# A change to a kernel

A Trainium2 kernel in raw Bass. Each change is traced through the code before it is run; then its result is given, and at the end why.

## The inputs

The reference program's inputs, by name, type and shape:

~~~text
L0_attn_x: float32 [2, 1024, 128]
L0_attn_Wq: float32 [128, 128]
L0_attn_Wk: float32 [128, 128]
L0_attn_Wv: float32 [128, 128]
L0_attn_Wo: float32 [128, 128]
L0_attn_W_down_kv: float32 [128, 32]
L0_attn_W_up_k: float32 [32, 128]
L0_attn_W_up_v: float32 [32, 128]
L0_ffn_router_w: float32 [160, 128]
L0_ffn_expert_bias: float32 [160]
L0_ffn_w_gate: float32 [160, 64, 128]
L0_ffn_w_down: float32 [160, 128, 64]
L0_ffn_w_gate_shared: float32 [64, 128]
L0_ffn_w_down_shared: float32 [128, 64]
L1_attn_M_init: float32 [128, 128]
L1_attn_eta_w: float32 [128]
L1_attn_eta_b: float32 [1]
L1_attn_alpha_w: float32 [128]
L1_attn_alpha_b: float32 [1]
L1_attn_gate_w: float32 [128]
L1_attn_gate_b: float32 [1]
L1_attn_vg_w1: float32 [128, 128]
L1_attn_vg_w2: float32 [128, 128]
L1_ffn_gate_w: float32 [8, 128]
L1_ffn_w13_weight: float32 [8, 512, 128]
L1_ffn_w2_weight: float32 [8, 128, 256]
~~~

## The kernel

This version passes the check below. Parts that the changes do not touch are left out, as marked.

~~~python
from contextlib import ExitStack
import concourse.bass as bass
import numpy as np
from concourse import mybir
F32 = mybir.dt.float32
BF16 = mybir.dt.bfloat16
F32R = mybir.dt.float32r
I32 = mybir.dt.int32
ALU = mybir.AluOpType
ACT = mybir.ActivationFunctionType
AX = mybir.AxisListType
P = 128
B, S, D = 2, 1024, 128
T = B * S
NT = T // P
G = 4
GW = T // G
TPG = NT // G
H, HD = 16, 8
NH = B * H
QT = S // P
# ... lines 22 to 27 left out
NE, EI, TOPK = 160, 64, 8
MT_N = NE * EI // P
ROUTED = 2.5
CB = 4
ZB = 4
CH = 64
NCH = S // CH
MAX_LR, MIN_DECAY, MAX_NORM, NORM_EPS = 0.2, 0.5, 30.0, 1e-5
# ... lines 36 to 43 left out
class Link:
    def __init__(self, eng, sem):
        self.eng, self.sem, self.n, self.turn = eng, sem, 0, 0
    def sign(self, ins):
        ins.then_inc(self.sem, 1)
        self.n += 1
        return ins
    def wait(self):
        self.eng.wait_ge(self.sem, self.n + self.turn)
# ... lines 53 to 58 left out
def build(nc, a, out):
    with ExitStack() as ctx:
        def sb(name, shape, dt=F32):
            return ctx.enter_context(nc.sbuf_tensor(name, shape, dt))
        def sem(name):
            return ctx.enter_context(nc.semaphore(name))
# ... lines 65 to 69 left out
        bank67 = ctx.enter_context(nc.psum_tensor("bank67", [P, 1024], F32))
        wide = [bank01, bank23, bank45, bank67]
        def bank(n):
            return wide[n // 2][:, (n % 2) * 512:(n % 2) * 512 + 512]
# ... lines 74 to 79 left out
        ident = sb("ident", [P, P])
        half = sb("half", [P, NT])
# ... lines 82 to 84 left out
        wo = sb("wo", [P, D])
# ... lines 86 to 91 left out
        late_f = big[:, 2 * S + 4 * P:3 * S]
# ... lines 93 to 101 left out
        k_stack = [[sb(f"k_stack{s}{u}", [P, S], BF16) for u in range(2)] for s in range(2)]
# ... lines 103 to 122 left out
        evac = [sb(f"evac{u}", [P, GW]) for u in range(2)]
# ... lines 124 to 129 left out
        oT = big[:, 0:T]
# ... lines 131 to 139 stand in the diff
        rest = [ring[:, (2 * g + 1) * S:(2 * g + 1) * S + TPG * NE].rearrange("p (t e) -> p t e", t=TPG) for g in range(G)]
        top = sb("top", [P, NT, 8])
        top_sum = sb("top_sum", [P, NT])
        early_table = sb("early_table", [P, 1])
        top_inv = sb("top_inv", [P, NT])
        cT_first = xn[:, :, :].rearrange("p t d -> p (t d)")
        cT_last = fold[0:NE - P, :, :].rearrange("p a b -> p (a b)")
        cb = [ring[:, u * T:(u + 1) * T] for u in range(CB)]
# ... lines 148 to 161 left out
        def ffn_parts(u, j):
# ... lines 163 to 168 stand in the diff
        accT = big[:, 0:T]
# ... lines 170 to 172 left out
        vg1T = sb("vg1T", [P, D])
# ... lines 174 to 179 stand in the diff
        vg2_cat = sb("vg2_cat", [P, 2 * D])
# ... lines 181 to 188 left out
        steps = sb("steps", [P, NCH, B, 3])
# ... lines 190 to 193 left out
        m_sq = sb("m_sq", [P, B, D])
        m_norm = sb("m_norm", [P, 4, B])
        out_sum = [sb(f"out_sum{b}", [P, CH]) for b in range(B)]
        memT = big[:, 3 * T:4 * T]
        def across(ap, n):
            return bass.AP(ap.tensor, ap.offset, [list(ap.ap[0]), [0, n]])
# ... lines 200 to 216 left out
        earlier = sb("earlier", [P, 4, 4])
# ... lines 218 to 240 left out
        xnT_ready = sem("xnT_ready")
# ... lines 242 to 272 left out
        pv_done = sem("pv_done")
# ... lines 274 to 279 left out
        s_clamped = corner_done
# ... lines 281 to 287 stand in the diff
        oT_psum = sem("oT_psum")
        oT_ready = sem("oT_ready")
        y_psum = sem("y_psum")
        x_ready = sem("x_ready")
# ... lines 292 to 327 left out
        side_ready = sem("side_ready")
        state_ready = [sem(f"state_ready{b}") for b in range(B)]
# ... lines 330 to 333 left out
        scale_ready = sem("scale_ready")
# ... lines 335 to 338 left out
        rows_ready = sem("rows_ready")
        norm_psum = sem("norm_psum")
# ... lines 341 to 344 left out
        shared_psum = sem("shared_psum")
        shared_act = sem("shared_act")
        logit_psum = sem("logit_psum")
        xh_ready = sem("xh_ready")
        bias_ready = sem("bias_ready")
        scaled_ready = sem("scaled_ready")
        gate_ready = sem("gate_ready")
        combine_ready = sem("combine_ready")
# ... lines 353 to 359 stand in the diff
        w_split = sem("w_split")
        hh_ready = sem("hh_ready")
        hl_ready = sem("hl_ready")
        moe_zero = sem("moe_zero")
# ... lines 364 to 367 left out
        hid_ready = sem("hid_ready")
# ... lines 369 to 388 left out
        def _(sp):
            for g in range(G):
                ts = slice(g * TPG, (g + 1) * TPG)
# ... lines 392 to 396 left out
                             (b_router[:], bass.AP(a["b_router"].tensor, 0, [[0, P], [1, NE]]))):
# ... lines 398 to 492 left out
            def load_rows(m, u, h):
                sp.dma_start(cb[u][:, h * S:(h + 1) * S], bass.AP(c_dram.tensor, m * (2 * T) + h * S, [[0, EI], [T, 2], [1, S]]))\
                    .then_inc((cb_early, cb_loaded)[h][u], 16)
            def load_rows2(e, u):
                for h in range(2):
                    sp.dma_start(cb[u][:, h * S:(h + 1) * S], bass.AP(c2_dram.tensor, e * T + h * S, [[0, P], [1, S]]))\
                        .then_inc(cb_loaded[2 * u + h], 16)
            sp.wait_ge(w_saved[0], 16 + NH // 2 * 16)
            sp.wait_ge(w_saved[1], 16 + NH // 2 * 32)
            for u in range(CB):
# ... lines 503 to 516 stand in the diff
                    load_rows(u, u, h)
            with sp.Fori(0, MT_N // CB - 1) as i:
# ... lines 519 to 539 left out
            for g in range(G):
                ts = slice(g * TPG, (g + 1) * TPG)
                sp.wait_ge(x_ready, G * 3 + g + 1)
                sp.dma_start(x_dram(out)[:, ts, :], x[:, ts, :]).then_inc(stored, 16)
            sp.wait_ge(stored, 16 * G)
        @block.gpsimd
        def _(pool):
            link = Link(pool, pool_link)
            link(pool.memset(ident[:], 0.0))
            pool.affine_select(out=ident[:], in_=ident[:], compare_op=ALU.not_equal, fill=1.0, base=0,
                               pattern=[[-1, P]], channel_multiplier=1).then_inc(consts, 1)
            pool.iota(time, [[1, S]], base=-(S // 2), channel_multiplier=0).then_inc(table, 1)
            pool.iota(diagonal, [[1, P]], base=0, channel_multiplier=-1).then_inc(table, 1)
# ... lines 553 to 558 stand in the diff
                link.sign(pool.memset(v_cur[u][:, :, HD:HD + 1], 1.0))
            link(pool.memset(head_ones[:], 1.0))
# ... lines 561 to 565 left out
            def norm(k):
                for g in range(G):
                    ts = slice(g * TPG, (g + 1) * TPG)
                    pool.wait_ge(var_ready, G * k + g + 1)
                    link(pool.tensor_scalar(rstd[:, ts], mv[:, ts, 1], EPS, None, ALU.add))
                    pool.tensor_tensor(rstd[:, ts], rstd[:, ts], half[:, ts], ALU.pow).then_inc(rstd_ready, 1)
            norm(0)
            def late_part(k):
                g, s_ = 2 + k // 4, k % 4
                part, cols = late_parts[k], slice(g % 2 * GW, (g % 2 + 1) * GW)
# ... lines 576 to 631 left out
            def fast_products(i, u):
                pool.wait_ge(pv_done, i * (2 * QT) + ((u + 1) * QT + RING))
# ... lines 634 to 653 left out
            for u in range(2):
# ... lines 655 to 669 stand in the diff
            pool.sem_inc(moe_zero, 1)
            link(pool.memset(earlier[:], 0.0))
            for i in range(4):
                if i < 3:
                    link.sign(pool.memset(earlier[:, i, i + 1:4], 1.0))
                link.sign(pool.memset(needed[:, i:i + 1], 2.0 - i))
            for e in range(NE2):
                link.sign(pool.memset(order8[:, e:e + 1], float(NE2 - e)))
            link.wait()
# ... lines 679 to 682 left out
            link.wait()
# ... lines 684 to 694 left out
            for h in range(2):
                ts = slice(h * NT // 2, (h + 1) * NT // 2)
# ... lines 697 to 704 left out
            for g in range(G):
                cols = slice(g * GW, (g + 1) * GW)
# ... lines 707 to 709 left out
        def _(act):
# ... lines 711 to 718 left out
            def norm(k, follow):
                for g in range(G):
                    n = G * k + g
                    act.wait_ge(xnT_psum, n + 1)
                    cols = slice(g * GW, (g + 1) * GW)
                    act.activation(xnT[:, cols], bank(n % 2), ACT.Copy).then_inc(xnT_ready, 1)
                    if g:
                        follow(g - 1)
            def high_x(g, k=3):
                cols = slice(g * GW, (g + 1) * GW)
# ... lines 729 to 800 left out
            with act.Else():
# ... lines 802 to 807 left out
                act.sem_inc(prT_ready, CREDIT)
                with act.Fori(0, NH // 2) as i:
                    for c in range(2 * QT + 1):
# ... lines 811 to 817 left out
                        if c >= 1:
# ... lines 819 to 821 left out
                            act.activation(prT[(c - 1) % 2], wide[2][:], ACT.Copy).then_inc(prT_ready, 1)
            for g in range(G):
                act.wait_ge(oT_psum, g + 1)
                act.activation(oT[:, g * GW:(g + 1) * GW], bank(g % 2), ACT.Copy).then_inc(oT_ready, 1)
            act.activation(early_table[:], half[:, 0:1], ACT.Sigmoid)
            def take_logits(g):
                act.wait_ge(logit_psum, g + 1)
# ... lines 829 to 858 stand in the diff
                ready(act, weighted, n - 1)
                act.wait_ge(done, n + CREDIT)
                act.activation(hh[(c - 1) % 2][:], hidden, ACT.Copy).then_inc(split, 1)
            with act.Fori(0, MT_N // 2) as i:
                for c in range(2 * G):
                    n = i * (2 * G) + c
                    ready(act, z_psum, n)
                    act.activation(bank(4 + c % ZB), bank(4 + c % ZB), ACT.Silu).then_inc(silu_ready, 1)
                    high_part(n, c, bank(4 + (c - 1) % ZB), hid_ready, down_done, hh_ready)
            high_part(MT_N * G, 0, bank(4 + ZB - 1), hid_ready, down_done, hh_ready)
            for g in range(G):
                act.wait_ge(acc_done, 1)
                act.activation(accT[:, g * GW:(g + 1) * GW], bank(g), ACT.Copy).then_inc(accT_ready, 1)
            act.wait_ge(fold_psum, 1)
            link(act.activation(vg2_cat[:, 0:D], vg2T[:], ACT.Copy, scale=1.0 / CH))
            act.activation(vg2_cat[:, D:2 * D], bank(2)[:, 0:D], ACT.Copy, scale=1.0 / CH).then_inc(fold_ready, 1)
            for b in range(B):
                act.activation(state[b][:, D:2 * D], bank(2)[:, D:2 * D], ACT.Copy).then_inc(fold_ready, 1)
# ... lines 877 to 879 left out
            act.activation(half_rows, bank(4)[0:2 * B * NCH, 0:D], ACT.Copy).then_inc(km_ready, 1)
            act.wait_ge(gate_psum, 1)
            act.activation(by_chunk[:, 0, :], bank(4)[:, 0:B * NCH], ACT.Sigmoid, bias=b_tok[:, 2:3]).then_inc(gate_row, 1)
            act.wait_ge(steps_ready, 1)
            for b in range(B):
                act.activation(kept[b], state[b][:], ACT.Copy, scale=steps[:, 0, b, 0:1]).then_inc(side_ready, 1)
            for n in range(NCH):
                act.wait_ge(scale_ready, n + 1)
# ... lines 888 to 891 left out
                if n < NCH - 1:
                    act.wait_ge(state_ready[0], n + 1)
                    act.activation(m_sq[:, 0, :], state[0][:, 0:D], ACT.Square, accum_out=m_norm[:, 0, 0:1]).then_inc(side_ready, 1)
                for b in range(B):
# ... lines 896 to 902 stand in the diff
            act.activation(exp8, soft[:], ACT.Exp).then_inc(exp2_ready, 1)
            high_x(G - 1)
            act.sem_inc(silu2_ready, CREDIT)
            for g in range(G):
                ready(act, gate_z, g)
                act.activation(gated[g], bank(2 * (g % 2)), ACT.Silu).then_inc(silu2_ready, 1)
                ready(act, up_z, g)
                act.activation(first_up[g], bank(2 * (g % 2) + 1), ACT.Copy).then_inc(first_taken, 1)
            for c in range(2):
                ready(act, gate_z, G + c)
                act.activation(act_out[c], bank(4 + 2 * c), ACT.Silu).then_inc(silu2_ready, 1)
            for g in range(G):
                act.wait_ge(c2T_psum, g + 1)
                ins = act.activation(cb[0][:, g * GW:(g + 1) * GW], bank(g), ACT.Copy)
                if g % 2:
                    ins.then_inc(cb_loaded[g // 2], 16)
            act.sem_inc(hh2_ready, CREDIT)
            def take_c2T(h):
                act.wait_ge(c2T_psum, G + h + 1)
                act.activation(c2T[:, h * S:(h + 1) * S], wide[h][0:NE2, :], ACT.Copy).then_inc(c2T_ready, 1)
# ... lines 923 to 947 left out
        def _(pe):
            pe.wait_ge(consts, 1)
            def norm(k, read_group=None, spares=0):
                for g in range(G):
                    n = G * k + g
                    if g >= 2:
                        pe.wait_ge(xnT_ready, n - 1)
                    for _ in range(spares if g else 0):
                        pe.matmul(bank(n % 2), hh[0][:, 0:P], hh[0][:], start=True, stop=True)
                    pe.wait_ge(xn_ready, n + 1)
                    for t in range(TPG):
                        ins = pe.transpose(bank(n % 2)[:, t * P:(t + 1) * P], xn[:, g * TPG + t, :], ident[:])
                    ins.then_inc(xnT_psum, 1)
                    if read_group and g:
                        read_group(g - 1)
                if read_group:
                    read_group(G - 1)
            def spare(n, count):
                for _ in range(count):
                    pe.matmul(bank(n), xh[:, 0:P], xh[:, 0:GW], start=True, stop=True)
# ... lines 968 to 981 left out
            def products_of(g):
                cols = xnT[:, g * GW:(g + 1) * GW]
# ... lines 984 to 989 left out
                pe.matmul(bank(2 + g % 2), wq[:], cols, start=True, stop=True).then_inc(q_psum, 1)
                pe.matmul(bank(4 + g % 2), a_up[:, 0:D], cols, start=True, stop=True).then_inc(k_psum, 1)
# ... lines 992 to 1007 left out
            pe.matmul(bank(6)[0:1, 0:G], ones[:, 0:1], qk_sums[:], start=True, stop=True).then_inc(bound_psum, 1)
            pe.wait_ge(bound_part, 1)
# ... lines 1010 to 1015 stand in the diff
                    pe.wait_ge(oT_ready, g - 1)
                for t in range(TPG):
                    ins = pe.transpose(bank(g % 2)[:, t * P:(t + 1) * P],
                                       o_heads[:, q0 + t, 1 + b * H:1 + (b + 1) * H, :].rearrange("p n d -> p (n d)"), ident[:])
# ... lines 1020 to 1023 left out
            with pe.If(fast == 1):
                pe.sem_inc(first_half, CREDIT)
                pe.sem_inc(whole, CREDIT)
                pe.sem_inc(pv_done, RING)
# ... lines 1028 to 1080 left out
                body(NH // 2 - 1, 0, True)
                turn_heads(0)
# ... lines 1083 to 1088 stand in the diff
                pe.sem_inc(o_psum, CREDIT)
                with pe.Fori(0, NH // 2) as i:
                    for c in range(2 * QT + 2):
# ... lines 1092 to 1107 left out
                        if c >= 2:
# ... lines 1109 to 1111 left out
                            ready(pe, prT_ready, n)
                            free(pe, o_ready, n)
                            for k in range(QT):
                                ins = pe.matmul(bank(6 + c % 2)[:, 0:HD], prT[c % 2][:, k * P:(k + 1) * P],
                                                v_cur[u][:, k, 0:HD], start=(k == 0), stop=(k == QT - 1))
# ... lines 1117 to 1132 stand in the diff
            projection(2)
            projection(3)
# ... lines 1135 to 1139 left out
            def router_logits(g):
                pe.wait_ge(xnT_ready, G + g + 1)
                for t in range(TPG):
                    ins = pe.matmul(logits1(g)[:, t // 2, t % 2 * NE:(t % 2 + 1) * NE], xnT[:, (g * TPG + t) * P:(g * TPG + t + 1) * P],
                                    w_router[:], start=False, stop=True, skip_group_check=True)
                ins.then_inc(logit_psum, 1)
                if g < G - 2:
                    pe.wait_ge(gate_ready, g + 1)
                    router_biases(g + 2)
            pe.wait_ge(bias_ready, 1)
# ... lines 1150 to 1181 stand in the diff
            def three(out_, w, x_, stop, start=True):
                for k, (i, j) in enumerate(((0, 0), (1, 0), (0, 1))):
                    ins = pe.matmul(out_, w[i], x_[j], start=start and k == 0, stop=stop and k == 2,
                                    skip_group_check=not start)
# ... lines 1186 to 1189 left out
            def down_high(done_step, w, n, ready_high, opens=False):
                ready(pe, ready_high, n)
                for k, part in enumerate(w):
                    ins = pe.matmul(bank(done_step % G), part, hh[done_step % 2][:], start=opens and k == 0, stop=False,
                                    skip_group_check=True)
# ... lines 1195 to 1199 left out
            with pe.Fori(0, MT_N // CB) as i:
                for c in range(turn_):
                    n, u, g = i * turn_ + c, c // G, c % G
# ... lines 1203 to 1215 stand in the diff
                for t in range(TPG):
                    ins = pe.transpose(bank(4 + g)[:, t * P:(t + 1) * P], accT[:, g * GW + t * P:g * GW + (t + 1) * P], ident[:])
# ... lines 1218 to 1221 left out
            def half_sums(h):
# ... lines 1223 to 1226 left out
                    ins = pe.matmul(bank(4)[0:2 * B * NCH, 0:D], by_half[:, t, :], xn[:, t, :], start=(t == 0), stop=(t == NT - 1))
# ... lines 1228 to 1234 stand in the diff
                pe.matmul(bank(2 + g % 2)[0:2, :], w_tok[:, 0:2], xnT[:, g * GW:(g + 1) * GW], start=True, stop=True).then_inc(tok_psum, 1)
            spare(1, 14)
            norm(2, token_scalars)
# ... lines 1238 to 1244 left out
            pe.transpose(bank(5)[:, 0:2 * C2], half_rows, ident[0:2 * C2, 0:2 * C2]).then_inc(km_psum, 1)
            spare(7, 2)
            pe.wait_ge(km_ready, 2)
            pe.matmul(bank(4)[:, 0:B * NCH], across(w_tok[:, 2:3], P), k_mean[:], start=True, stop=True).then_inc(gate_psum, 1)
            spare(7, 6)
            pe.wait_ge(steps_ready, 1)
            pe.wait_ge(fold_ready, 1 + B)
            for n in range(NCH):
# ... lines 1253 to 1265 stand in the diff
                    if n:
                        pe.wait_ge(out_taken[b], n)
                    pe.matmul(bank(4 + b)[:, 0:CH], state[b][:, 0:D], chunk[b], start=True, stop=True)
                spare(7, 2)
# ... lines 1270 to 1283 left out
            def router_logits2(g):
                pe.wait_ge(xnT_ready, 3 * G + g + 1)
# ... lines 1286 to 1295 left out
            for g in range(G):
                cols = slice(g * GW, (g + 1) * GW)
# ... lines 1298 to 1304 left out
            for c in range(2):
                cols = slice(c * GW, (c + 1) * GW)
# ... lines 1307 to 1323 left out
            def ffn_step(i, c, last):
# ... lines 1325 to 1328 left out
                cols = slice(g * GW, (g + 1) * GW)
# ... lines 1330 to 1338 left out
                if ahead:
                    free(pe, gated_ready, n + G)
                    three(bank(5 + 2 * (c % 2)), ffn_parts(u, 1), (xh[:, cols], xl[:, cols]), True).then_inc(up_z, 1)
# ... lines 1342 to 1355 left out
            for g in range(G):
                pe.wait_ge(accT2_ready, g + 1)
                for t in range(TPG):
                    ins = pe.transpose(bank(4 + g)[:, t * P:(t + 1) * P], accT[:, g * GW + t * P:g * GW + (t + 1) * P], ident[:])
                ins.then_inc(acc2_psum, 1)
# ... lines 1361 to 1370 stand in the diff
                            dve.wait_ge(x_ready, G * (k - 1) + g + 1)
                        for t in tiles:
                            link.sign(dve.bn_stats(stats[:, t, :], x[:, t, :]))
                        link.wait()
                        for t in tiles:
                            ins = dve.bn_aggr(mv[:, t, :], stats[:, t, :])
                            if t < tiles[-1]:
                                link.sign(ins)
                        link.wait()
                        ins.then_inc(var_ready, 1)
                    if g >= 1:
                        tiles = range((g - 1) * TPG, g * TPG)
                        dve.wait_ge(rstd_ready, G * k + g)
                        for t in tiles:
                            ins = dve.tensor_scalar(xn[:, t, :], x[:, t, :], mv[:, t, 0:1], rstd[:, t:t + 1], ALU.subtract, ALU.mult)
                            if t < tiles[-1]:
                                link.sign(ins)
                        link.wait()
                        ins.then_inc(xn_ready, 1)
            def low_x(k, g):
                cols = slice(g * GW, (g + 1) * GW)
# ... lines 1392 to 1456 left out
            with dve.If(fast == 1):
# ... lines 1458 to 1472 left out
                def finish(n, u, part):
# ... lines 1474 to 1481 left out
                    else:
                        flink.wait()
                        for h in range(2):
                            inv = o_inv[:, u, h:QT:2]
# ... lines 1486 to 1515 left out
            with dve.Else():
# ... lines 1517 to 1521 left out
                with dve.Fori(0, NH // 2) as i:
                    per_turn = 2 * QT * 4
                    slink.turn = i * per_turn
                    for c in range(2 * QT + 2):
# ... lines 1526 to 1536 left out
                        if c >= 2:
                            n, u, q = i * (2 * QT) + (c - 2), (c - 2) // QT, (c - 2) % QT
                            ready(dve, exp_ready, n)
                            slink(dve.reciprocal(row[:, c % 2, 3:4], row[:, c % 2, 2:3]))
                            ready(dve, o_psum, n)
                            o_tile = o_heads[:, q, :, :].rearrange("p n d -> p (n d)")
                            dve.tensor_scalar(o_tile[:, bass.ds((i * 2 + (u + 1)) * HD, HD)], bank(6 + c % 2)[:, 0:HD],
                                              row[:, c % 2, 3:4], None, ALU.mult).then_inc(o_ready, 1)
# ... lines 1545 to 1556 stand in the diff
                dve.wait_ge(gate_ready, g + 1)
                for t in tiles:
                    link.sign(dve.max(top[:, t, :], gates[:, t, :]))
                link.wait()
                left = rest[g]
                for t in tiles:
                    link.sign(dve.match_replace(left[:, t % TPG, :], top[:, t, :], gates[:, t, :], -1.0))
                link(dve.tensor_reduce(top_sum[:, ts], top[:, ts, :], AX.X, ALU.add))
# ... lines 1565 to 1577 stand in the diff
                ready(dve, high_ready, n - 1)
                dve.wait_ge(done, n + (1 + CREDIT))
                dve.tensor_tensor(hl[(c - 1) % 2][:], hidden, hh[(c - 1) % 2][:].bitcast(F32), ALU.subtract).then_inc(split, 1)
            with dve.Fori(0, MT_N // CB) as i:
                for c in range(CB * G):
                    n, u, g = i * (CB * G) + c, c // G, c % G
                    if g % 2 == 0:
                        dve.wait_ge((cb_early, cb_loaded)[g // 2][u], i * 16 + 16)
                    ready(dve, silu_ready, n)
# ... lines 1587 to 1598 stand in the diff
                if h == 0:
                    dve.wait_ge(halves_zero, 1)
                for half_ in range(2):
                    ins = dve.tensor_scalar(half_column(half_, 0, ts.start, ts.stop), inv_norm[half_ * CH:(half_ + 1) * CH, ts],
# ... lines 1603 to 1605 left out
                link.wait()
                ins.then_inc(by_half_ready, 1)
            def chunk_sums(g):
                dve.wait_ge(tok_ready, g + 1)
                dve.tensor_reduce(tok_sum[:, g * GW // CH:(g + 1) * GW // CH],
                                  tok_rows[:, g * GW:(g + 1) * GW].rearrange("p (c t) -> p c t", t=CH), AX.X, ALU.add).then_inc(tok_sums, 1)
# ... lines 1612 to 1632 left out
            def take_out(n):
                for b in range(B):
                    dve.wait_ge(side_ready, B + 5 * n + (2 if n < NCH - 1 else 1) + b)
                    dve.scalar_tensor_tensor(memT[:, b * S + n * CH:b * S + (n + 1) * CH], bank(4 + b)[:, 0:CH], m_norm[:, 3, b:b + 1],
                                             out_sum[b][:], ALU.mult, ALU.add).then_inc(out_taken[b], 1)
            for n in range(NCH):
                dve.wait_ge(norm_psum, n + 1)
                dve.tensor_copy(m_norm[:, 1, :], bank(6)[:, 256:256 + B]).then_inc(norm_sq, 1)
                if n:
                    take_out(n - 1)
                for b in range(B):
                    dve.wait_ge(old_psum[b], n + 1)
                    dve.wait_ge(side_ready, 5 * n + b + 1)
                    link.sign(dve.scalar_tensor_tensor(kept[b], bank(2 + b)[:, 0:2 * D], steps[:, n, b, 1:2], kept[b], ALU.mult, ALU.add))
                    if b == 0:
                        dve.wait_ge(norm_ready, n + 1)
# ... lines 1649 to 1658 stand in the diff
                    for b in range(B):
                        link.sign(dve.tensor_scalar(kept[b], kept[b], m_norm[:, 3, b:b + 1], None, ALU.mult))
# ... lines 1661 to 1671 stand in the diff
                dve.wait_ge(mem_psum, g + 1)
                dve.tensor_tensor(x[:, ts, :], x[:, ts, :], bank(g).rearrange("p (t d) -> p t d", t=TPG), ALU.add)\
                    .then_inc(x_ready, 1)
            norm(3)
# ... lines 1676 to 1680 left out
            dve.tensor_tensor(soft[:], logits, by_row(r_max[:], NE2), ALU.subtract).then_inc(shifted, 1)
# ... lines 1682 to 1741 left out
            for g in range(G):
                ts = slice(g * TPG, (g + 1) * TPG)
# ... lines 1744 to 1772 left out
~~~

## The check

Each version is built for the chip and then run in the instruction-level simulator with its race detector on. The run must end, and the outputs must be finite and agree with the reference within bounds. A version can fail by a data race, a semaphore race, a deadlock, NaN or inf, wrong values, a read of memory that it has not written, or a refusal by the build. The simulator fills memory that was never written with NaN and refuses most reads of bytes that still belong to an earlier tile.

## Change 1, to the kernel above

~~~diff
--- before.py
+++ after.py
@@ -131,9 +131,10 @@
         w_router = sb("w_router", [P, NE])
         b_router = sb("b_router", [P, NE])
         b_part = [sb(f"b_part{u}", [P, NE], F32R) for u in range(3)]
-        b_rest = sb("b_rest", [P, NE])
+        b_rest = late_f[:, 0:NE]
         bias_rows = sb("bias_rows", [P, NE], F32R)
         ones_r = sb("ones_r", [P, P], F32R)
+        pair_rows = sb("pair_rows", [P, P])
         w_shared = sb("w_shared", [P, EI])
         wd_shared = sb("wd_shared", [EI, D])
         gates = big[:, 2 * T:2 * T + NT * NE].rearrange("p (t e) -> p t e", t=NT)
@@ -163,6 +164,7 @@
             return [w_parts[:, u * 6 * D + (3 * k + j) * D:u * 6 * D + (3 * k + j + 1) * D] for k in range(2)]
         act_out = [q_stack[0][u][:].bitcast(F32) for u in range(2)]
         shared_hid = act_out + [k_stack[0][u][:].bitcast(F32) for u in range(2)]
+        shared_z = [k_stack[1][u][:].bitcast(F32) for u in range(2)] + [evac[u][:] for u in range(2)]
         hid = [q_stack[1][u][:].bitcast(F32) for u in range(2)]
         hh = [sb(f"hh{u}", [P, GW], F32R) for u in range(2)]
         hl = [sb(f"hl{u}", [P, GW], F32R) for u in range(2)]
@@ -174,6 +176,7 @@
         vg2 = sb("vg2", [P, D])
         vg2T = sb("vg2T", [P, D])
         ones = sb("ones", [P, P])
+        norm_unit = sb("norm_unit", [P, 1])
         root = sb("root", [P, NT])
         state = [sb(f"state{b}", [P, 2 * D]) for b in range(B)]
         kept = [ring[:, 7 * S + b * 2 * D:7 * S + (b + 1) * 2 * D] for b in range(B)]
@@ -281,7 +284,7 @@
         max_ready = evac_ready
         exp_ready = exp_done
         prT_psum = evacT_psum
-        prT_ready = sem("prT_ready")
+        prT_ready = pv_done
         o_psum = first_half
         o_ready = head_ready
         o_all = sem("o_all")
@@ -353,7 +356,8 @@
         xl_ready = sem("xl_ready")
         cT_psum = sem("cT_psum")
         cT_ready = sem("cT_ready")
-        cT_end = sem("cT_end")
+        spread_psum = sem("spread_psum")
+        shared_ready = sem("shared_ready")
         c_saved = sem("c_saved")
         cb_early = [sem(f"cb_early{u}") for u in range(CB)]
         cb_loaded = [sem(f"cb_loaded{u}") for u in range(CB)]
@@ -503,14 +507,13 @@
                 load_pair(u, u)
             for g in range(G):
                 cols = slice(g * GW, (g + 1) * GW)
-                sp.wait_ge(cT_ready, min(2 * g + 2, 2 * G - 1))
-                if g == G - 1:
-                    sp.wait_ge(cT_end, 1)
+                sp.wait_ge(cT_ready, 2 * g + 1)
                 sp.dma_start(c_dram[0:P, cols], cT_first[:, cols]).then_inc(c_saved, 16)
+                sp.wait_ge(cT_ready, 2 * g + 2)
                 sp.dma_start(c_dram[P:NE, cols], cT_last[:, cols]).then_inc(c_saved, 16)
                 if g % 2:
                     sp.wait_ge(c_saved, 2 * (g + 1) * 16)
-                    for u in range(2):
+                    for u in range(g // 2, 2):
                         load_rows(u, u, g // 2)
             for u in range(2, CB):
                 for h in range(2):
@@ -553,6 +556,7 @@
             link(pool.memset(half[:], -0.5))
             link(pool.memset(root[:], 0.5))
             link(pool.memset(ones[:], 1.0))
+            link(pool.memset(norm_unit[:], 1.0 / (MAX_NORM * MAX_NORM)))
             link(pool.memset(m_norm[:], 0.0))
             for u in range(2):
                 link(pool.memset(v_cur[u][:], 0.0))
@@ -655,15 +659,18 @@
                 split_chunk(NH // 2 - 1, u)
             pool.wait_ge(w1_loaded, 4 * 16)
             link(pool.tensor_copy(ones_r[:], ones[:]))
+            for e in range(2):
+                link.sign(pool.tensor_copy(pair_rows[:, e:P:2], across(ident[:, e:e + 1], EI)))
+            link.wait()
             link(pool.tensor_copy(b_part[0][:], b_router[:]))
-            link(pool.tensor_tensor(b_rest[:], b_router[:], b_part[0][:].bitcast(F32), ALU.subtract))
-            link(pool.tensor_copy(b_part[1][:], b_rest[:]))
-            link(pool.tensor_tensor(b_rest[:], b_rest[:], b_part[1][:].bitcast(F32), ALU.subtract))
-            link(pool.tensor_copy(b_part[2][:], b_rest[:]))
+            link(pool.tensor_tensor(b_rest, b_router[:], b_part[0][:].bitcast(F32), ALU.subtract))
+            link(pool.tensor_copy(b_part[1][:], b_rest))
+            link(pool.tensor_tensor(b_rest, b_rest, b_part[1][:].bitcast(F32), ALU.subtract))
+            link(pool.tensor_copy(b_part[2][:], b_rest))
             for u in range(3):
                 link(pool.tensor_scalar(b_part[u][:], b_part[u][:].bitcast(F32), ident[:, u:u + 1], None, ALU.mult))
-            link(pool.tensor_tensor(b_rest[:], b_part[0][:].bitcast(F32), b_part[1][:].bitcast(F32), ALU.add))
-            pool.tensor_tensor(bias_rows[:], b_rest[:], b_part[2][:].bitcast(F32), ALU.add).then_inc(bias_ready, 1)
+            link(pool.tensor_tensor(b_rest, b_part[0][:].bitcast(F32), b_part[1][:].bitcast(F32), ALU.add))
+            pool.tensor_tensor(bias_rows[:], b_rest, b_part[2][:].bitcast(F32), ALU.add).then_inc(bias_ready, 1)
             pool.wait_ge(o_all, 1)
             link.sign(pool.memset(hid[0], 0.0))
             link(pool.memset(hid[1], 0.0))
@@ -829,30 +836,40 @@
                 act.activation(gates[:, g * TPG:(g + 1) * TPG, :].rearrange("p (b t) e -> p b t e", b=2),
                                logits1(g).rearrange("p b (t e) -> p b t e", t=2), ACT.Sigmoid).then_inc(gate_ready, 1)
             def take_group(g):
+                act.wait_ge(shared_psum, g + 1)
+                act.activation(shared_z[g][0:EI], bank(2 + g % 2)[0:EI, :], ACT.Copy)
+                act.activation(shared_hid[g][0:EI], bank(2 + g % 2)[0:EI, :], ACT.Sigmoid).then_inc(shared_act, 1)
                 take_logits(g)
                 high_x(g, 1)
-            def take_shared(g):
-                act.wait_ge(shared_psum, g + 1)
-                act.activation(shared_hid[g][0:EI], bank(2 + g % 2)[0:EI, :], ACT.Silu).then_inc(shared_act, 1)
             act.wait_ge(w_saved[0], 16 + NH // 2 * 16)
+            act.wait_ge(moe_zero, 1)
             norm(1, take_group)
             take_group(G - 1)
-            act.wait_ge(moe_zero, 1)
             def take_cT(g):
                 cols = slice(g * GW, (g + 1) * GW)
                 act.wait_ge(cT_psum, g + 1)
                 act.activation(cT_first[:, cols], bank(4 + g % 2), ACT.Copy).then_inc(cT_ready, 1)
-                if g < G - 1:
-                    act.activation(cT_last[:, cols], bank(6 + g % 2)[0:NE - P, :], ACT.Copy).then_inc(cT_ready, 1)
-            for g in range(G):
-                if g < 2:
-                    take_shared(2 * g)
-                    take_shared(2 * g + 1)
+                act.activation(cT_last[:, cols], bank(6 + g % 2)[0:NE - P, :], ACT.Copy).then_inc(cT_ready, 1)
+            def take_spread(k):
+                act.wait_ge(spread_psum, k + 1)
+                ins = act.activation(cb[0][:, (2 + k) * GW:(3 + k) * GW], bank(6 + k), ACT.Copy)
+                if k:
+                    ins.then_inc(cb_loaded[0], 16)
+            def scale_chosen(g):
                 act.wait_ge(combine_ready, g + 1)
                 for t in range(TPG):
                     act.activation(rest[g][:, t, :], rest[g][:, t, :], ACT.Copy, scale=top_inv[:, g * TPG + t:g * TPG + t + 1])\
                         .then_inc(scaled_ready, 1)
-                take_cT(g)
+            scale_chosen(0)
+            scale_chosen(1)
+            act.activation(early_table[:], half[:, 0:1], ACT.Silu)
+            take_cT(0)
+            scale_chosen(2)
+            take_cT(1)
+            take_cT(2)
+            take_cT(3)
+            take_spread(0)
+            take_spread(1)
             act.sem_inc(silu_ready, CREDIT)
             act.sem_inc(hh_ready, CREDIT - 1)
             def high_part(n, c, hidden, weighted, done, split):
@@ -896,7 +913,7 @@
                     act.wait_ge(out_psum[b], n + 1)
                     act.activation(out_sum[b][:], bank(4 + b)[:, CH:2 * CH], ACT.Copy).then_inc(side_ready, 1)
                 for b in range(B if n < NCH - 1 else 0):
-                    act.wait_ge(state_ready[b], n + 1)
+                    act.wait_ge(state_ready[b], (b + 1) * (n + 1))
                     act.activation(kept[b], state[b][:], ACT.Copy, scale=steps[:, n + 1, b, 0:1]).then_inc(side_ready, 1)
             norm(3, high_x)
             act.wait_ge(shifted, 1)
@@ -1010,6 +1027,14 @@
             pe.transpose(bank(5)[0:1, 0:H], bound[0:H, 4:5], ident[0:H, 0:H]).then_inc(bound_psum, 1)
             pe.wait_ge(bound_root, 1)
             pe.matmul(bank(6)[:, 0:1], ones[0:1, :], bound[0:1, 1:2], start=True, stop=True).then_inc(bound_psum, 1)
+            def projection(g):
+                pe.wait_ge(oT_ready, g + 1)
+                if g >= 2:
+                    pe.wait_ge(x_ready, g - 1)
+                for t in range(TPG):
+                    ins = pe.matmul(bank(2 + g % 2)[:, t * P:(t + 1) * P], oT[:, g * GW + t * P:g * GW + (t + 1) * P], wo[:],
+                                    start=True, stop=True)
+                ins.then_inc(y_psum, 1)
             def turn_heads(g):
                 b, q0 = g // 2, (g % 2) * TPG
                 if g >= 2:
@@ -1083,6 +1108,8 @@
                 turn_heads(1)
                 for half_ in range(2):
                     turn(NH, 0, half_)
+                projection(0)
+                projection(1)
             with pe.Else():
                 pe.sem_inc(s_psum, CREDIT)
                 pe.sem_inc(prT_psum, CREDIT)
@@ -1117,16 +1144,8 @@
                             ins.then_inc(o_psum, 1)
                 turn_heads(0)
                 turn_heads(1)
-            def projection(g):
-                pe.wait_ge(oT_ready, g + 1)
-                if g >= 2:
-                    pe.wait_ge(x_ready, g - 1)
-                for t in range(TPG):
-                    ins = pe.matmul(bank(2 + g % 2)[:, t * P:(t + 1) * P], oT[:, g * GW + t * P:g * GW + (t + 1) * P], wo[:],
-                                    start=True, stop=True)
-                ins.then_inc(y_psum, 1)
-            projection(0)
-            projection(1)
+                projection(0)
+                projection(1)
             pe.wait_ge(o_all, 1)
             turn_heads(2)
             turn_heads(3)
@@ -1150,32 +1169,45 @@
             for g in range(2):
                 router_biases(g)
             def shared_hidden(g):
+                pe.wait_ge(x_ready, min(g + 3, G))
                 if g >= 2:
                     pe.wait_ge(shared_act, g - 1)
                 pe.matmul(bank(2 + g % 2)[0:EI, :], w_shared[:], xnT[:, g * GW:(g + 1) * GW], start=True, stop=True)\
                     .then_inc(shared_psum, 1)
-            norm(1, router_logits, 4)
-            pe.wait_ge(x_ready, G)
-            for g in range(G):
-                if g < 2:
-                    shared_hidden(2 * g)
-                    shared_hidden(2 * g + 1)
-                if g == 0:
-                    pe.wait_ge(gate_ready, G)
-                if g == 2:
-                    pe.wait_ge(shared_act, G)
-                    for k in range(G):
-                        pe.matmul(bank(k), wd_shared[:], shared_hid[k][0:EI], start=True, stop=False, skip_group_check=True)
+            def tokens_of(g):
+                pe.wait_ge(xnT_ready, G + g + 1)
+                shared_hidden(g)
+                router_logits(g)
+            norm(1, tokens_of)
+            def clear_sums(times):
+                for g in range(times * G):
+                    pe.matmul(bank(g % G), hh[0][:, 0:P], hh[1][:], start=True, stop=False, skip_group_check=True)
+            pe.wait_ge(shared_act, G)
+            clear_sums(4)
+            pe.wait_ge(gate_ready, G)
+            def shared_sum(g):
+                pe.wait_ge(shared_ready, g + 1)
+                return pe.matmul(bank(g), wd_shared[:], shared_hid[g][0:EI], start=False, stop=False, skip_group_check=True)
+            for g in range(G):
                 if g >= 2:
                     pe.wait_ge(cT_ready, 2 * (g - 1))
                 for t in range(TPG):
-                    pe.wait_ge(scaled_ready, g * TPG + t + 1)
+                    if g < G - 1:
+                        pe.wait_ge(scaled_ready, g * TPG + t + 1)
+                    elif t == 0:
+                        pe.wait_ge(combine_ready, G)
                     pe.transpose(bank(4 + g % 2)[:, t * P:(t + 1) * P], rest[g][:, t, 0:P], ident[:])
                     ins = pe.transpose(bank(6 + g % 2)[0:NE - P, t * P:(t + 1) * P], rest[g][:, t, P:NE], ident[:])
                 ins.then_inc(cT_psum, 1)
+                if g < 2:
+                    clear_sums(1)
+                if g == 1:
+                    shared_sum(0)
+            for k in range(2):
+                pe.wait_ge(cT_ready, 2 * (3 + k))
+                pe.matmul(bank(6 + k), pair_rows[:], cT_first[:, (2 + k) * GW:(3 + k) * GW], start=True, stop=True).then_inc(spread_psum, 1)
             pe.wait_ge(moe_zero, 1)
-            pe.wait_ge(cT_ready, 2 * G - 1)
-            pe.wait_ge(cT_end, 1)
+            pe.wait_ge(cT_ready, 2 * G)
             pe.wait_ge(xl_ready, G)
             for opened in (z_psum, down_done, low_used):
                 pe.sem_inc(opened, CREDIT)
@@ -1203,13 +1235,18 @@
                     cols = slice(g * GW, (g + 1) * GW)
                     if g == 0:
                         pe.wait_ge(parts_loaded[u], i * 32 + 32)
+                    if c == 2:
+                        pe.wait_ge(cb_loaded[0], 16)
                     pe.wait_ge(hl_ready, n + (CREDIT + 3 - ZB))
                     three(bank(4 + c % ZB), up_parts(u), (xh[:, cols], xl[:, cols]), True).then_inc(z_psum, 1)
                     down_low((c - 3) % turn_, down((c - 3) % turn_), n - 3, hl_ready, CREDIT + 1).then_inc(low_used, 1)
                     down_high((c - 2) % turn_, down((c - 2) % turn_), n - 2, hh_ready).then_inc(down_done, 1)
             for c in range(2):
                 down_low(turn_ - 3 + c, down(turn_ - 3 + c), MT_N * G - 3 + c, hl_ready, CREDIT + 1).then_inc(low_used, 1)
+                if c == 0:
+                    shared_sum(1)
                 down_high(turn_ - 2 + c, down(turn_ - 2 + c), MT_N * G - 2 + c, hh_ready).then_inc(down_done, 1)
+                shared_sum(2 + c)
             down_low(turn_ - 1, down(turn_ - 1), MT_N * G - 1, hl_ready, CREDIT + 1).then_inc(acc_done, 1)
             for g in range(G):
                 pe.wait_ge(accT_ready, g + 1)
@@ -1228,7 +1265,7 @@
                 return ins
             def token_scalars(g):
                 if g < G - 1:
-                    spare(7, 2)
+                    spare(4, 2)
                 pe.wait_ge(xnT_ready, 2 * G + g + 1)
                 if g >= 2:
                     pe.wait_ge(tok_ready, g - 1)
@@ -1253,13 +1290,13 @@
                 chunk = [xnT[:, b * S + n * CH:b * S + (n + 1) * CH] for b in range(B)]
                 for b in range(B):
                     if n:
-                        pe.wait_ge(state_ready[b], n)
+                        pe.wait_ge(state_ready[b], (b + 1) * n)
                     pe.matmul(bank(b)[:, 0:CH], state[b][:, D:2 * D], chunk[b], start=True, stop=True).then_inc(mz_psum[b], 1)
-                if n:
-                    pe.wait_ge(rows_ready, n)
-                    pe.wait_ge(side_ready, B + 5 * (n - 1) + 1)
-                pe.matmul(bank(6)[:, 256:256 + B], ones[:], m_norm[:, 0, :], start=True, stop=True).then_inc(norm_psum, 1)
-                for b in range(B):
+                    if b == 0:
+                        if n:
+                            pe.wait_ge(rows_ready, n)
+                            pe.wait_ge(side_ready, B + 5 * (n - 1) + 1)
+                        pe.matmul(bank(6)[:, 256:256 + B], across(norm_unit[:], P), m_norm[:, 0, :], start=True, stop=True).then_inc(norm_psum, 1)
                     pe.matmul(bank(2 + b)[:, 0:2 * D], across(steps[:, n, b, 2:3], P), state[b][:],
                               start=True, stop=True).then_inc(old_psum[b], 1)
                 for b in range(B):
@@ -1361,10 +1398,12 @@
         @block.vector
         def _(dve):
             link = Link(dve, dve_link)
-            def norm(k):
+            def norm(k, make_x=None):
                 for g in range(G + 1):
                     if g < G:
                         tiles = range(g * TPG, (g + 1) * TPG)
+                        if make_x:
+                            make_x(g)
                         if k == 0:
                             dve.wait_ge(x_loaded, 16 * G)
                         else:
@@ -1545,12 +1584,16 @@
                     assert slink.n == per_turn
                 ready(dve, o_ready, NH * QT - 1)
                 dve.sem_inc(o_all, 1)
-            for g in range(G):
+            def add_projection(g):
                 ts = slice(g * TPG, (g + 1) * TPG)
                 dve.wait_ge(y_psum, g + 1)
                 dve.tensor_tensor(x[:, ts, :], x[:, ts, :], bank(2 + g % 2).rearrange("p (t d) -> p t d", t=TPG), ALU.add)\
                     .then_inc(x_ready, 1)
-            norm(1)
+            norm(1, add_projection)
+            def shared_product(g):
+                dve.wait_ge(shared_act, g + 1)
+                dve.tensor_tensor(shared_hid[g][0:EI], shared_hid[g][0:EI], shared_z[g][0:EI], ALU.mult).then_inc(shared_ready, 1)
+            shared_product(0)
             for g in range(G):
                 tiles = range(g * TPG, (g + 1) * TPG)
                 ts = slice(g * TPG, (g + 1) * TPG)
@@ -1565,13 +1608,18 @@
                 link(dve.tensor_scalar(top_sum[:, ts], top_sum[:, ts], 1e-9, -1.0 / ROUTED, ALU.add, ALU.mult))
                 link.sign(dve.reciprocal(top_inv[:, ts], top_sum[:, ts]))
                 link.wait()
-                dve.scalar_tensor_tensor(left[:, :, :], left[:, :, :], 0.0, gates[:, ts, :], ALU.max, ALU.subtract).then_inc(combine_ready, 1)
+                ins = dve.scalar_tensor_tensor(left[:, :, :], left[:, :, :], 0.0, gates[:, ts, :], ALU.max, ALU.subtract)
+                if g == G - 1:
+                    link(ins)
+                    inv = top_inv[:, ts]
+                    ins = dve.tensor_tensor(left[:, :, :], left[:, :, :],
+                                            bass.AP(inv.tensor, inv.offset, [list(inv.ap[0]), list(inv.ap[1]), [0, NE]]), ALU.mult)
+                ins.then_inc(combine_ready, 1)
             for g in range(G):
                 low_x(1, g)
-            dve.wait_ge(cT_psum, G)
-            dve.tensor_copy(cT_last[:, (G - 1) * GW:G * GW], bank(6 + (G - 1) % 2)[0:NE - P, :]).then_inc(cT_end, 1)
-            dve.wait_ge(cT_end, 1)
-            dve.wait_ge(cT_ready, 2 * G - 1)
+            for g in range(1, G):
+                shared_product(g)
+            dve.wait_ge(cT_ready, 2 * G)
             dve.memset(bank(4 + ZB - 1), 0.0).then_inc(hid_ready, CREDIT)
             dve.sem_inc(hl_ready, CREDIT + 1)
             def low_part(n, c, hidden, high_ready, done, split):
@@ -1587,12 +1635,12 @@
                     dve.tensor_tensor(bank(4 + c % ZB), bank(4 + c % ZB), cb[u][:, g * GW:(g + 1) * GW], ALU.mult).then_inc(hid_ready, 1)
                     low_part(n, c, bank(4 + (c - 1) % ZB), hh_ready, low_used, hl_ready)
             low_part(MT_N * G, 0, bank(4 + ZB - 1), hh_ready, low_used, hl_ready)
-            for g in range(G):
+            def add_experts(g):
                 ts = slice(g * TPG, (g + 1) * TPG)
                 dve.wait_ge(acc_psum, g + 1)
                 dve.tensor_tensor(x[:, ts, :], x[:, ts, :], bank(4 + g).rearrange("p (t d) -> p t d", t=TPG), ALU.add)\
                     .then_inc(x_ready, 1)
-            norm(2)
+            norm(2, add_experts)
             def inverse_norms(h):
                 ts = slice(h * NT // 2, (h + 1) * NT // 2)
                 dve.wait_ge(root_ready, h + 1)
@@ -1649,10 +1697,8 @@
                         if n:
                             dve.wait_ge(out_taken[0], n)
                             dve.wait_ge(out_taken[1], n)
-                        link(dve.tensor_scalar(m_norm[:, 3, :], m_norm[:, 2, :], 1e-6, None, ALU.add))
-                        link(dve.reciprocal(m_norm[:, 3, :], m_norm[:, 3, :]))
-                        dve.tensor_scalar(m_norm[:, 3, :], m_norm[:, 3, :], MAX_NORM, 1.0, ALU.mult, ALU.min)\
-                            .then_inc(scale_ready, 1)
+                        link(dve.tensor_scalar(m_norm[:, 3, :], m_norm[:, 2, :], 1e-6 / MAX_NORM, 1.0, ALU.add, ALU.max))
+                        dve.reciprocal(m_norm[:, 3, :], m_norm[:, 3, :]).then_inc(scale_ready, 1)
                 link.wait()
                 dve.wait_ge(scale_ready, n + 1)
                 if n < NCH - 1:
@@ -1661,11 +1707,13 @@
                     link.wait()
                     for b in range(B):
                         dve.wait_ge(err_psum[b], n + 1)
-                        dve.scalar_tensor_tensor(state[b][:], bank(6 + b)[:, 0:2 * D], steps[:, n, b, 1:2],
-                                                 kept[b], ALU.mult, ALU.add).then_inc(state_ready[b], 1)
-                    dve.wait_ge(state_ready[1], n + 1)
-                    dve.tensor_tensor_reduce(m_sq[:, 1, :], state[1][:, 0:D], state[1][:, 0:D], 1.0, 0.0,
-                                             ALU.mult, ALU.add, m_norm[:, 0, 1:2]).then_inc(rows_ready, 1)
+                        for cols in (slice(0, 2 * D),) if b == 0 else (slice(0, D), slice(D, 2 * D)):
+                            dve.scalar_tensor_tensor(state[b][:, cols], bank(6 + b)[:, cols], steps[:, n, b, 1:2],
+                                                     kept[b][:, cols], ALU.mult, ALU.add).then_inc(state_ready[b], 1)
+                            if b and cols.start == 0:
+                                dve.wait_ge(state_ready[1], 2 * n + 1)
+                                dve.tensor_tensor_reduce(m_sq[:, 1, :], state[1][:, 0:D], state[1][:, 0:D], 1.0, 0.0,
+                                                         ALU.mult, ALU.add, m_norm[:, 0, 1:2]).then_inc(rows_ready, 1)
             take_out(NCH - 1)
             for g in range(G):
                 ts = slice(g * TPG, (g + 1) * TPG)
~~~

### Trace

1. The hunks in order.
   - `b_rest` becomes `late_f[:, 0:NE]` (big, columns 2560:2720). `pair_rows` is new.
   - `shared_z` lies over `k_stack[1]` and `evac`. `norm_unit` [P,1] is new.
   - `prT_ready` is an alias of `pv_done`. `cT_end` goes; `spread_psum` and `shared_ready` come.
   - SP: cT waits are 2g+1 and 2g+2, and the second-half load of `cb[0]` is dropped.
   - Pool: fills `norm_unit` and `pair_rows`, and uses `b_rest` without `[:]`.
   - ACT: Sigmoid plus copy for the shared part; `take_spread` (banks 6 and 7 into `cb[0]`) and `scale_chosen`. `state_ready[1]` counts by two.
   - PE: `projection` moved into both branches, `tokens_of`, `clear_sums`, `shared_sum`, the spread matmuls, a wait at c == 2, spares on bank 4, and a reordered memory loop.
   - DVE: `norm(k, make_x)`, `shared_product`, the last group scaled by `top_inv`, all cT copies left to ACT, a shorter norm scale, and a split state[1] update.

2. `b_rest` and `pair_rows`. late_f is 3072-2560 = 512 columns, so 160 fit. oT ends at 2048 and `gates` starts at 4096, so neither overlaps. The other users of late_f are left out. `pair_rows[:, e:P:2]` has 64 columns and the source `across(ident[:, e:e+1], EI)` has 64 elements. Both copies are signed and waited. The later `bias_ready` increment follows, and `pe.wait_ge(bias_ready, 1)` precedes the spread matmuls. Row m of the product is cT_first row m%2, the same pattern as `[[0, EI], [T, 2], [1, S]]` for pair 0. Values agree.

3. `prT_ready = pv_done`. The non-fast branch does `act.sem_inc(prT_ready, CREDIT)`; the fast branch does `pe.sem_inc(pv_done, RING)`. The printed uses sit in exclusive branches or in `fast_products`. No mix is visible.

4. `norm(1, add_projection)`. Trip g=0: y_psum 1, x_ready 1, then statistics. Trip 2 needs y_psum 3; `projection(2)` waits x_ready 1, already given. Trip 3 needs x_ready 2, also given. On PE, `tokens_of(0)` runs after the transposes of g=1 and waits x_ready 3, which DVE gives at trip 2 without needing PE past `projection(2)`. No cycle. Bank 2+g%2 is rewritten by `shared_hidden(g)` after x_ready min(g+3, 4): for g=0 that is the read of projection 2, for g=1 that of projection 3. Closed.

5. Shared part. ACT copies then applies Sigmoid on bank 2+g%2, and `shared_act` rides on the second; the Trainium skill states that the ScalarE queue is strict FIFO. g=2 waits shared_act 1 and g=3 waits 2. The product is z times sigmoid(z), which equals Silu. `shared_product(0)` waits shared_act 1 and signals `shared_ready`, which `shared_sum(0)` waits on. The others come before the hot loop on DVE. PE's hot loop needs DVE anyway, so no cycle arises.

6. `clear_sums` opens banks 0 to 3 with start=True, from `hh`. Is hh zero there? The line that zeroes hh is left out; ACT waits `moe_zero` before `norm(1)`, so PE's `shared_act` wait comes after it. Nothing printed refutes zeros. The two later clears come before `shared_sum(0)`, and all other sums follow, so no shared sum is erased.

7. The spread. ACT's `take_cT` increments cT_ready twice per group, ending at 8. PE:
   `pe.wait_ge(cT_ready, 2 * (3 + k))`, then `pe.matmul(bank(6 + k), pair_rows[:], ...)`.
   k=0: cT_ready 6, bank 6 was last read by `take_cT(2)`, free. k=1: cT_ready 8, bank 7 was read by `take_cT(3)`, free.
   ACT then reads banks 6 and 7 into ring columns 1024:2048. That covers rest[0] (1024:1664), whose transposes ended before cT_psum 4. Closed for the destination.
   PE writes bank 6 again at c=2, after `pe.wait_ge(cb_loaded[0], 16)`; c=3 on bank 7 follows it. Closed for PE.

8. Who else touches banks 6 and 7 in that interval? DVE:
   `dve.wait_ge(cT_ready, 2 * G)` and directly `dve.memset(bank(4 + ZB - 1), 0.0).then_inc(hid_ready, CREDIT)`.
   ZB = 4, so the bank is 7. The wait is cT_ready 8, the very value that releases PE's k=1 matmul into bank 7. Does anything put the memset after `take_spread(1)`? The DVE waits before it are combine work, `low_x` and `shared_act`; `spread_psum` is waited only by ACT, and `cb_loaded[0]` is not waited by DVE before the memset. Does anything put it before the matmul? PE waits only `cT_ready` there and reads no `hid_ready`. So the memset, PE's write of bank 7 and ACT's read of bank 7 are mutually unordered.
   The before version had no spread: bank 7 was free once its last cT part was taken, so the same memset was safe. The Trainium skill's PSUM page says TensorE writing and VectorE writing one bank and quadrant together raise a collision. Here both cover all partitions and, from the same semaphore value, may start close together.

9. The consequences also fit. If the memset lands before the spread, bank 7 holds coefficients when the first `high_part` and `low_part` read it as the zero hidden part. If it lands between the matmul and ACT's copy, half of cb[0] columns 1536:2048 becomes zero. Correction: all of those 512 columns would, since one bank is 512 wide. Neither order is right; only a memset after ACT's read would be.

10. Remaining places. Last-group scaling: `link(ins)` precedes the in-place multiply, then combine_ready 4; PE waits `combine_ready, G` at t=0. Fine. `spare(4, 2)` in `token_scalars(0)` follows the transposes of group 1, which need xn of group 1, produced after DVE's read of bank 4. Fine. Memory loop: norm is divided by 30, then max(norm/30 + 1e-6/30, 1), reciprocal: the same scale as min(30/(norm+1e-6), 1). state_ready[1] reaches 2(n+1) and its waits use (b+1). The norm matmul into bank 6 follows state_ready[0] n, after DVE's read of that bank. Closed.

11. The deciding fault is bank 7: the spread matmul and its ACT read against the DVE memset, all released by cT_ready 8. It is unordered on every schedule and met before the expert loop, ahead of any wrong output. The forecast is a data race on PSUM.

Verdict before the run: it fails with a data race (chance of passing: 4 in 100).

### Result

The version failed with a data race.

~~~text
PsumBankConflict: PSUM bank conflict (core 0): DVE WRITE(bank67) and the earlier PE WRITE(bank67) both use PSUM bank 7, partitions 0-31, and nothing orders them: the earlier instruction is PE instruction #1538 and engine DVE is only synchronized with PE instructions through #1536.
Prior Instruction I-4175 :  PE Matmult wait:S[cT_ready]>=8 out=[dt.float32@bank67_set+512:[[1024, 128], [1, 512]]] in=[dt.float32@xn_set+1536:[[2048, 128], [1, 512]], dt.float32@pair_rows_set:[[128, 128], [1, 128]]] start_tensor_calc=True stop_tensor_calc=True tile_size=(128, 128) tile_position=(0, 0)  update:S[spread_psum]++1
Current Instruction I-7052 : DVE Memset out=[dt.float32@bank67_set+512:[[1024, 128], [1, 512]]] mode=Const constant=0  update:S[hid_ready]+=2
~~~

## Trying a fix

Step 8 found this fault. I-4175, the second spread matmul, and I-7052, DVE's memset, both write bank 7 and are released by cT_ready 8. A repair must hold the memset behind take_spread(1), whose read increments cb_loaded[0] by 16; spread_psum alone would leave that read exposed.

~~~diff
--- before.py
+++ after.py
@@ -1621,4 +1621,5 @@
                 shared_product(g)
             dve.wait_ge(cT_ready, 2 * G)
+            dve.wait_ge(cb_loaded[0], 16)
             dve.memset(bank(4 + ZB - 1), 0.0).then_inc(hid_ready, CREDIT)
             dve.sem_inc(hl_ready, CREDIT + 1)
~~~

The wait orders both the spread matmul and ACT's copy before the memset. Neither needs anything that DVE does later, so no cycle arises. The first 16 on cb_loaded[0] comes from ACT alone, since SP skips that half, and later loads likely follow DVE's use of cb[0]; the count stays that of the loop. The remaining risk is a second fault in the expert or memory loop, or in left-out users of evac and state_ready[1]. Chance of passing: 84 in 100.

The patched version passed the check.

The run confirms that the added wait removes the reported conflict and that no second fault shows in the simulator; the patched version was not run on a chip. It cures the fault. It gives up an overlap: PE's step c == 0 waits on `hl_ready`, which DVE now raises only after ACT's spread read. The forecast's remark on later loads guessed at left-out lines. The other hunks, not run alone, are not proven.

## Why change 1 failed

The rule is on the Trainium skill's PSUM page: two engines that use one bank and quadrant need an order between them, whatever bytes they touch. Before change 1 there was no spread. Bank 7's last user was DVE's own `cT_last` copy, covered by `cT_end`, so the same memset was safe.

A run on a chip could go wrong: the page gives `PSUM_COLLISION` and damaged data for overlapping accesses, and without an overlap the two wrong orders of step 9 remain.

The trace in hindsight. The forecast was right, by the right cause, and step 8 decided it. Step 8 is false in "the memset, PE's write of bank 7 and ACT's read of bank 7 are mutually unordered": `spread_psum` orders ACT's read after PE's write; only the memset is unordered with both. Step 11 repeats it with "all released by cT_ready 8": ACT's read is released by `spread_psum` 2. Step 9's "half of cb[0] columns 1536:2048" was corrected there to all 512. Steps 2, 3 and 6 rested on left-out lines (users of late_f, other uses of `pv_done`, the zeroing of hh); the patched version's pass showed no fault in them in the simulator, for the branches that the run took. No second fault was named.

To carry over. When a change puts one more write and read of a PSUM bank after its former last use, check every later user on other engines: a wait on the former last use's semaphore no longer covers the bank by itself. A user that has to come after the new read needs an order behind it, by a wait for a signal given once that read has completed or through other waits that already follow it.
